# A change to a kernel

A Trainium2 kernel in raw Bass. Each change is traced through the code before it is run; then its result is given, and at the end why.

## The inputs

The reference program's inputs, by name, type and shape:

~~~text
x: float32 [32, 256, 256]
ctx_1024: float32 [32, 77, 256]
L0_attn_in_proj_w: float32 [1160, 256]
L0_attn_conv_w: float32 [512, 4]
L0_attn_conv_b: float32 [512]
L0_attn_A_log: float32 [8]
L0_attn_D_param: float32 [8]
L0_attn_dt_bias: float32 [8]
L0_attn_norm_w: float32 [512]
L0_attn_out_proj_w: float32 [256, 512]
L0_xattn_Wq: float32 [1024, 256]
L0_xattn_bq: float32 [1024]
L0_xattn_Wk: float32 [1024, 256]
L0_xattn_bk: float32 [1024]
L0_xattn_Wv: float32 [1024, 256]
L0_xattn_bv: float32 [1024]
L0_xattn_Wo: float32 [256, 1024]
L0_xattn_bo: float32 [256]
L0_ffn_gate_w: float32 [256, 8]
L0_ffn_w1: float32 [8, 256, 512]
L0_ffn_b1: float32 [8, 512]
L0_ffn_w2: float32 [8, 512, 256]
L0_ffn_b2: float32 [8, 256]
L0_ffn_ln_g: float32 [8, 256]
L0_ffn_ln_b: float32 [8, 256]
~~~

## The kernel

This version passes the check below. Parts that the changes do not touch are left out, as marked.

~~~python
import math
from contextlib import ExitStack
import numpy as np
import concourse.bass as bass
from concourse import mybir
ALU = mybir.AluOpType
ACT = mybir.ActivationFunctionType
AX = mybir.AxisListType
F32 = mybir.dt.float32
F32R = mybir.dt.float32r
U32 = mybir.dt.uint32
P = 128
D = 256
L = 256
KD = D // P
NT = L // P
PEEL = 4
BF16 = mybir.dt.bfloat16
I32 = mybir.dt.int32
E = 8
F = 512
MF = F // P
TOKEN, FIRST, MORE, LESS = D, D + 1, D + 2, D + 3
WIDE = D + 4
class Item:
    def __init__(self, turn, slot, per=2):
        self.turn, self.slot, self.per = turn, slot, per
        self.par = slot % 2
    @property
    def half(self):
        return self.turn * (self.per // 2) + self.slot // 2
    def ago(self, n):
        return Item(self.turn + (self.slot - n) // self.per, (self.slot - n) % self.per, self.per)
    def known(self):
        return isinstance(self.turn, int)
    def value(self):
        return self.per * self.turn + self.slot
    def before(self, n):
        return self.known() and self.value() < n
    def count(self, per, done):
        return self.turn * (self.per * per) + (self.slot * per + done)
class Signals:
    def __init__(self, nc, held):
        self.nc, self.held, self.taken = nc, held, []
# ... lines 45 to 48 left out
        for semaphore in self.taken:
            eng.sem_clear(semaphore)
def run_steps(eng, n, stages, spare=0, per=2, peel=PEEL):
    last = max(lag for _, lag in stages)
    turns = (n - spare - peel) // per
    after = peel + turns * per
    def peeled(s):
        for stage, lag in stages:
            if 0 <= s - lag < n:
                stage(Item(*divmod(s - lag, per), per))
    for s in range(peel):
        peeled(s)
    with eng.Fori(peel // per, peel // per + turns) as turn:
        for slot in range(per):
            for stage, lag in stages:
                stage(Item(turn, slot, per).ago(lag))
    for s in range(after, n + last):
        peeled(s)
def wait_apart(dve, spare, *waits):
    for semaphore, value in waits:
# ... lines 69 to 75 left out
def mixer_phase(nc, n_seq, signals, following, xT, x, x1, w_in, w_out, norm_w, conv_w, conv_b, A_log, D_param, dt_bias, masks):
    H, N_STATE, D_CONV, DI = 8, 64, 4, 512
    HD = DI // H
# ... lines 79 to 82 left out
    with ExitStack() as ctx:
        def sb(name, shape, dt=F32):
            return ctx.enter_context(nc.sbuf_tensor("a_" + name, shape, dt))
        def sem(name):
            return signals.take("a_" + name)
# ... lines 88 to 100 left out
        upto, after, ident = mk[:, 0, :], mk[:, 1, :], mk[:, 2, :]
        spare = sb("spare", [P, 1])
# ... lines 103 to 143 left out
        ve = sb("ve", [P, NT])
# ... lines 145 to 174 left out
        s_xlo, s_cx, s_xd, s_lm, s_t2, s_y, s_ri, s_ve, s_rs = (
# ... lines 176 to 427 left out
        def _(dve):
# ... lines 429 to 446 left out
            def taps(first, end):
                def run(b):
                    if first == 0:
                        dve.wait_ge(s_tap, b.count(1, 1))
                    for k in range(first, end):
                        for m in range(MI):
                            if k:
                                dve.wait_ge(s_conv, b.count(12, 4 * (k - 1) + m + 1))
                            dve.scalar_tensor_tensor(out=conv[:, m, :], in0=xc_pad[:, m, k:k + L],
                                                     scalar=cw[:, m, k:k + 1], in1=conv[:, m, :],
                                                     op0=ALU.mult, op1=ALU.add).then_inc(s_conv, 1)
                return run
# ... lines 459 to 487 left out
            def weigh(c):
                def run(b):
                    dve.wait_ge(s_exp, b.count(NT, c + 1))
                    dve.wait_ge(s_gm, b.count(1, 1))
                    if not b.before(1):
                        dve.wait_ge(s_Y, b.ago(1).count(NT, c + 1))
                    dve.tensor_tensor(mt[:, c, :, :], e_x[:, c, :, :],
                                      g_m[:, 2 * c, :].unsqueeze(1).to_broadcast([P, H, P]), ALU.mult
                                      ).then_inc(s_mt, 1)
                return run
            def silu_conv(b):
# ... lines 499 to 503 left out
            def log_decay(b):
# ... lines 505 to 514 left out
            def residual(b):
# ... lines 516 to 520 left out
                for c in range(NT):
                    dve.scalar_tensor_tensor(out=res[:, c, :], in0=ps_out[:, c, :], scalar=rinv[:, b.par, c:c + 1],
                                             in1=x_f[:, b.par, c, :], op0=ALU.mult, op1=ALU.add).then_inc(s_res, 1)
# ... lines 524 to 527 left out
                wait_apart(dve, spare[0:1, :], (s_st, b.count(NT, NT)), *free)
                for c in range(NT):
                    dve.bn_aggr(mv[:, c, :], st[:, c, :]).then_inc(s_mv, 1)
            def normalise(b):
                dve.wait_ge(s_rs, b.count(1, 1))
                if not b.before(2):
                    dve.wait_ge(s_x1_out[b.par], b.half * 16)
                for c in range(NT):
                    dve.tensor_scalar(x1_t[:, b.par, c, :], res[:, c, :], mv[:, c, 0:1], rstd[:, c:c + 1],
                                      ALU.subtract, ALU.mult).then_inc(s_x1, 1)
            def add_d(b):
                dve.wait_ge(s_xd, b.count(1, 1))
                for c in range(NT):
                    dve.wait_ge(s_Y, b.count(NT, c + 1))
                    if not b.before(1):
                        dve.wait_ge(s_y, b.ago(1).count(NT, NT))
                    dve.tensor_tensor(t1[:, c, :], p01[:, c, :], xd[:, c, :], ALU.add).then_inc(s_t1, 1)
# ... lines 545 to 548 left out
                dve.tensor_tensor(off_r[:, :].rearrange("p (h d) -> p h d", h=H),
                                  p7[:, :].rearrange("p (h d) -> p h d", h=H),
                                  rc[:, 0:H].unsqueeze(2).to_broadcast([P, H, HD]), ALU.mult).then_inc(s_or, 1)
# ... lines 552 to 556 left out
            def x_high_next(b):
                if not (b.known() and b.value() + 1 >= n_seq):
                    x_high(b.ago(-1))
            def prep_once(b):
                if b.before(1):
                    dve.wait_ge(s_load, 16 * N_LOADS)
                    dve.wait_ge(s_whi_a, len(W_PARTS) + 1)
                    dve.tensor_scalar(a_neg[:, :], a_neg[:, :], -1.0, None, ALU.mult).then_inc(s_wprep, 1)
# ... lines 565 to 572 stand in the diff
                pool.wait_ge(s_xhi, b.count(1, 1))
                if not b.before(2):
                    pool.wait_ge(s_bc, b.ago(2).count(1, 1))
                pool.tensor_tensor(xT_lo[:, b.par, :, :], xT_f[:, b.par, :, :], xT_hi[:, b.par, :, :].bitcast(F32),
                                   ALU.subtract).then_inc(s_xlo, 1)
            def scale_x(b):
# ... lines 579 to 582 left out
                pool.tensor_tensor(cx[:, :].rearrange("p (h d) -> p h d", h=H),
                                   x_t[:, 0, :].rearrange("p (h d) -> p h d", h=H),
                                   rc[:, H:2 * H].unsqueeze(2).to_broadcast([P, H, HD]), ALU.mult).then_inc(s_cx, 1)
# ... lines 586 to 601 left out
            def join(b):
                pool.wait_ge(s_t1, b.count(NT, 1))
                if not b.before(2):
                    pool.wait_ge(s_yT, b.ago(2).count(1, 1))
                    pool.wait_ge(s_sq, b.ago(2).count(NT, NT))
                pool.wait_ge(s_zs, b.count(1, 1))
                pool.tensor_tensor(y[:, b.par, 0, :], t1[:, 0, :], zs[:, b.par, 0, :], ALU.mult).then_inc(s_y, 1)
                pool.wait_ge(s_or, b.count(1, 1))
                if not b.before(1):
                    pool.wait_ge(s_y, b.ago(1).count(NT, NT))
                pool.tensor_tensor(t2[:, :], t1[:, 1, :], off_r[:, :], ALU.add).then_inc(s_t2, 1)
                pool.wait_ge(s_t2, b.count(1, 1))
                pool.tensor_tensor(y[:, b.par, 1, :], t2[:, :], zs[:, b.par, 1, :], ALU.mult).then_inc(s_y, 1)
# ... lines 615 to 623 left out
            def inv_std(b):
# ... lines 625 to 627 left out
                pool.tensor_tensor(ve[:, :], mv[:, :, 1], ln_eps[:, :], ALU.add).then_inc(s_ve, 1)
                pool.wait_ge(s_ve, b.count(1, 1))
                if not b.before(1):
                    pool.wait_ge(s_x1, b.ago(1).count(NT, NT))
                pool.tensor_tensor(rstd[:, :], ve[:, :], pow_half[:, 0:NT], ALU.pow).then_inc(s_rs, 1)
# ... lines 633 to 643 left out
        self.item, self.v, self.par = item, v, v % 2
    def ago(self, n):
        back = -((self.v - n) // self.PER)
        return Unit(self.item.ago(back), (self.v - n) % self.PER)
    def before(self, n):
        return self.item.known() and self.item.value() * self.PER + self.v < n
    def count(self, per, done):
        return self.item.count(self.PER * per, self.v * per + done)
# ... lines 652 to 661 left out
class Routing:
    def __init__(self, nc, ctx, n_seq, gate_w, w_parts, slots, lanes):
        def sb(name, shape, dt=F32):
            return ctx.enter_context(nc.sbuf_tensor("r_" + name, shape, dt))
        self.gate_w, self.w_parts, self.slots, self.lanes = gate_w, w_parts, slots, lanes
        self.n_tok = n_seq * L
        self.region = self.n_tok + L
# ... lines 669 to 674 stand in the diff
        self.own = sb("own", [P, self.n_tiles])
        self.free = sb("free", [1, E], I32)
        self.none = sb("none", [P, NT, WIDE])
class AttentionWeights:
# ... lines 679 to 681 left out
    def __init__(self, nc, ctx, signals, wq, bq, wk, bk, wv, bv, wo, bo, masks):
        def sb(name, shape):
            return ctx.enter_context(nc.sbuf_tensor("b_" + name, shape, F32))
# ... lines 685 to 694 left out
    def load(self, sp):
        wq, bq, wk, bk, wv, bv, wo, bo, masks = self.sources
# ... lines 697 to 704 left out
        sp.dma_start(self.mk[:, :, :], masks).then_inc(self.s_c, 16)
def attention_phase(nc, n_seq, signals, done_with, x1, ctxT, x2, weights, routing):
    LK, H, HD = 77, 16, 64
# ... lines 708 to 712 left out
    with ExitStack() as ctx:
        def sb(name, shape, dt=F32):
            return ctx.enter_context(nc.sbuf_tensor("b_" + name, shape, dt))
        def sem(name):
            return signals.take("b_" + name)
# ... lines 718 to 725 left out
        spare = sb("spare", [P, 1])
        pow_half = sb("pow_half", [P, 1])
        ln_eps = sb("ln_eps", [P, 1])
        xa = sb("xa", [P, 2, NT, D])
        xr = sb("xr", [P, 2, NT, D])
# ... lines 731 to 750 left out
        ve = sb("ve", [P, 2])
        rstd = sb("rstd", [P, 2])
        x2_t = sb("x2_t", [P, 2, NT, WIDE])
        gw = sb("gw", [P, KD, E])
        before = sb("before", [P, P], BF16)
# ... lines 756 to 779 left out
        tok = sb("tok", [P, NT])
        stride = sb("stride", [P, NT])
        nobody = sb("nobody", [P, NT])
# ... lines 783 to 799 left out
        s_whi, s_wlo, s_zero = sem("whi"), [sem(f"wlo{i}") for i in range(3)], sem("zero")
        s_xa_in, s_xr_in, s_c_in, s_x2_out = ([sem(f"{n}{i}") for i in range(2)]
# ... lines 802 to 808 left out
        s_clo, s_xrb, s_ve, s_rs = (sem(n) for n in ("clo", "xrb", "ve", "rs"))
# ... lines 810 to 812 left out
        s_held, s_blank, s_none, s_free, s_init = sem("held"), sem("blank"), sem("none"), sem("free"), sem("init")
        s_e0, s_tok, s_next, s_pw, s_we, s_tok0 = (sem(n) for n in ("e0", "tok", "next", "pw", "we", "tok0"))
# ... lines 815 to 834 left out
        def _(sp):
            def rows(a, b):
# ... lines 837 to 839 left out
            def load_xa(b):
                if not b.before(2):
                    sp.wait_ge(s_x, b.ago(2).count(1, 1))
                sp.dma_start(xa[:, b.par, :, :], rows(x1, b)).then_inc(s_xa_in[b.par], 16)
            def load_c(b):
# ... lines 845 to 847 left out
                sp.dma_start(c_f[:, b.par, :, :], ctxT[:, :, bass.ds(b.value() * LK, LK)]).then_inc(s_c_in[b.par], 16)
            def load_xr(b):
                if not b.before(2):
                    sp.wait_ge(s_xrb, b.ago(2).count(1, 1))
                sp.dma_start(xr[:, b.par, :, :], rows(x1, b)).then_inc(s_xr_in[b.par], 16)
            def store(b):
                sp.wait_ge(s_x2, b.count(NT, NT))
                sp.dma_start(rows(x2, b), x2_t[:, b.par, :, 0:D]).then_inc(s_x2_out[b.par], 16)
# ... lines 856 to 864 left out
            def store_part(b):
                sp.wait_ge(s_wlo2, b.count(1, 1))
                sp.dma_start(routing.parts[bass.ds(b.value(), 1), :, :].rearrange("o p n -> (o p) n"),
# ... lines 868 to 872 left out
            sp.dma_start(tok[:, :], routing.lanes).then_inc(s_const, 16)
            run_steps(sp, n_seq, [(load_c, 0), (load_xa_ahead, 0), (load_part, 0), (load_xr, 1), (store_part, 1),
                                  (store, 3)], spare=2, peel=8)
# ... lines 876 to 891 stand in the diff
            def turn_x(b):
                pe.wait_ge(s_xa_in[b.par], b.half * 16 + 16)
# ... lines 894 to 902 left out
            def queries_keys(u):
# ... lines 904 to 906 left out
                if m == 0:
                    pe.wait_ge(s_xhi, b.count(1, 1))
                    pe.wait_ge(s_xlo, b.count(1, 1))
                    pe.wait_ge(s_c_in[b.par], b.half * 16 + 16)
# ... lines 911 to 952 left out
            def turn_p(u):
                pe.wait_ge(s_exp, u.count(1, 1))
                if not u.before(1):
                    prev = u.ago(1)
# ... lines 957 to 1039 left out
        def _(act):
# ... lines 1041 to 1051 left out
            def copy_qk(u):
# ... lines 1053 to 1057 left out
                for i in range(2):
                    half = slice(HD * i, HD * i + HD)
# ... lines 1060 to 1085 left out
            run_steps(act, n_seq, by_unit(
                [(copy_qk, 0, 1), (copy_p_odd, 1, 2), (exps, 0, 2), (o_high, 3, 2)],
                {1: [(copy_x2T(0), 3)], 5: [(x_high, 0)], 6: [(copy_x2T(1), 3)]}), peel=8)
        @block.vector
        def _(dve):
            dve.memset(kz[:, :, :, :, :], 0.0).then_inc(s_zero, 1)
            dve.memset(vv[:, :, :, :], 1.0).then_inc(s_zero, 1)
# ... lines 1093 to 1099 stand in the diff
                split_low(dve, i, hi, lo)
            dve.wait_ge(s_c, 16 * weights.CONSTANTS)
            dve.wait_ge(s_zero, 3)
# ... lines 1103 to 1108 left out
            def c_high(b):
                dve.wait_ge(s_c_in[b.par], b.half * 16 + 16)
# ... lines 1111 to 1113 left out
            def copy_v(half):
                def run(b):
                    dve.wait_ge(s_v, b.count(2, half + 1))
                    if not b.before(2):
                        dve.wait_ge(s_o, b.ago(2).count(8, 8))
                    dve.tensor_tensor(vv[:, b.par, 8 * half:8 * half + 8, 0:HD],
                                      ps_x[0:LK, :].rearrange("p (h d) -> p h d", h=8),
                                      bv_b[0:LK, 512 * half:512 * half + 512].rearrange("p (h d) -> p h d", h=8),
                                      ALU.add).then_inc(s_vc, 1)
                return run
            def subtract_max(u):
                dve.wait_ge(s_s, u.count(1, 1))
                s = ps_s[u.par][:, 0:G * LK].rearrange("p (g k) -> p g k", g=G)
                dve.tensor_reduce(mx[:, u.par, :], s, AX.X, ALU.max).then_inc(s_mx, 1)
# ... lines 1128 to 1151 left out
            def residual(u):
# ... lines 1153 to 1165 left out
            def normalise(u):
# ... lines 1167 to 1215 left out
            def weigh(b):
                dve.wait_ge(s_e2, b.count(1, 1))
                dve.tensor_scalar(e2p[:, :], e2[:, :], 1.0, None, ALU.add).then_inc(s_p1r, 1)
                dve.wait_ge(s_p1r, b.count(2, 1))
                if not b.before(1):
                    dve.wait_ge(s_pw, b.ago(1).count(1, 1))
                dve.reciprocal(wt[:, :, 0], e2p[:, :]).then_inc(s_p1r, 1)
                dve.wait_ge(s_p1r, b.count(2, 2))
                dve.tensor_tensor(wt[:, :, 1], e2[:, :], wt[:, :, 0], ALU.mult).then_inc(s_w2, 1)
                dve.wait_ge(s_w2, b.count(3, 1))
                dve.tensor_copy(x2_t[:, b.par, :, LESS], wt[:, :, 1]).then_inc(s_w2, 1)
                dve.tensor_tensor(x2_t[:, b.par, :, MORE], wt[:, :, 0], wt[:, :, 1], ALU.subtract).then_inc(s_w2, 1)
# ... lines 1228 to 1249 left out
            def tile_table():
                n_tiles, step = routing.n_tiles, iter(range(1, 20))
# ... lines 1252 to 1299 left out
        def _(pool):
            done_with.clear(pool)
            for e in range(E):
                pool.memset(iota_e[:, e:e + 1], float(e)).then_inc(s_init, 1)
                pool.memset(origin[:, e:e + 1], float(e * routing.region))
                pool.memset(base[:, e:e + 1], float(e * routing.region)).then_inc(s_init, 1)
            pool.wait_ge(s_c, 16 * weights.CONSTANTS)
            pool.wait_ge(s_zero, 6)
# ... lines 1308 to 1313 left out
            def add_bo(b):
                pool.wait_ge(s_xr_in[b.par], b.half * 16 + 16)
                if not b.before(2):
                    pool.wait_ge(s_res, b.ago(2).count(NT, NT))
                pool.tensor_tensor(xrb[:, b.par, :, :], xr[:, b.par, :, :],
                                   bo_b[:, :].unsqueeze(1).to_broadcast([P, NT, D]), ALU.add).then_inc(s_xrb, 1)
            def inv_std(u):
# ... lines 1321 to 1324 left out
                pool.tensor_tensor(ve[:, j:j + 1], mv[:, j, 1:2], ln_eps[:, :], ALU.add).then_inc(s_ve, 1)
                pool.wait_ge(s_ve, b.count(NT, j + 1))
                if not b.before(1):
                    pool.wait_ge(s_x2, b.ago(1).count(NT, j + 1))
                pool.tensor_tensor(rstd[:, j:j + 1], ve[:, j:j + 1], pow_half[:, :], ALU.pow).then_inc(s_rs, 1)
            c_low(Item(0, 0))
# ... lines 1331 to 1339 stand in the diff
            def cut_part(b):
                pool.wait_ge(s_wraw[b.par], b.half * 16 + 16)
                if not b.before(2):
                    pool.wait_ge(s_wst[b.par], b.half * 16)
                pool.sem_inc(s_held, 1)
# ... lines 1345 to 1353 left out
            def send(b):
                pool.wait_ge(s_w2, b.count(3, 3))
                pool.wait_ge(s_e0, b.count(1, 1))
                pool.tensor_tensor(pw[:, :, :, :].rearrange("p c n e -> p (c n) e"),
                                   picked[:, :, :, :].rearrange("p c n e -> p (c n) e"),
                                   wt[:, :, :].rearrange("p c n -> p (c n)").unsqueeze(2).to_broadcast([P, 2 * NT, E]),
                                   ALU.mult).then_inc(s_pw, 1)
                if b.before(1):
                    pool.wait_ge(s_const, 16 * 3)
# ... lines 1363 to 1369 stand in the diff
                                   ALU.add).then_inc(s_we, 1)
                pool.wait_ge(s_tok, b.count(1, 1))
                pool.tensor_tensor(tok[:, :], tok[:, :], stride[:, :], ALU.add).then_inc(s_next, 1)
                pool.wait_ge(s_pos, b.count(1, 1))
                pool.wait_ge(s_x2, b.count(NT, NT))
                pool.sem_inc(s_held, 1)
                for c in range(NT):
                    for n in range(2):
                        pool.indirect_dma_start(
                            routing.sent, bass.IndirectOffsetOnAxis(pos[:, b.par, 2 * c + n:2 * c + n + 1], 0),
                            x2_t[:, b.par, c, :], None).then_inc(s_scat[b.par], 16)
            run_steps(pool, n_seq, by_unit(
                [(inv_std, 4, 2)], {1: [(exp_gap, 4)], 3: [(send, 4)], 5: [(c_low_later, 0), (add_bo, 1)],
# ... lines 1383 to 1389 stand in the diff
    X = 4
    with ExitStack() as ctx:
        def sb(name, shape, dt=F32):
            return ctx.enter_context(nc.sbuf_tensor("c_" + name, shape, dt))
        def sem(name):
            return signals.take("c_" + name)
# ... lines 1396 to 1400 left out
        spare = sb("spare", [P, 1])
        pow_half = sb("pow_half", [P, NT])
        xa = sb("xa", [P, X, NT, WIDE])
# ... lines 1404 to 1408 left out
        xb = sb("xb", [P, 2, NT, D])
        yy = sb("yy", [P, NT, D])
        st = sb("st", [P, NT, 6])
        mv = sb("mv", [P, 2, NT, 2])
        ve = sb("ve", [P, 2, NT])
        rs = sb("rs", [P, NT])
        tt = sb("tt", [P, 2, NT, D])
# ... lines 1416 to 1434 stand in the diff
        def first_row(eng, t):
            last = routing.sent.shape[0] - T
            return eng.value_load(routing.table[0:1, 0, bass.ds(t.value(), 1)], min_val=0, max_val=last)
        def tile_rows(a, r):
            return a[bass.ds(r, T), :].rearrange("(c p) d -> p c d", p=P)
        @block.sync
        def _(sp):
            def load(t):
                r, e = first_row(sp, t), expert_of(sp, t)
                if not t.before(X):
                    sp.wait_ge(s_xb, t.ago(X).count(1, 1))
                    sp.wait_ge(s_to, t.ago(X).count(1, 1))
                    sp.wait_ge(s_share, t.ago(X).count(1, 1))
                    sp.wait_ge(s_x, t.ago(X).count(1, 1))
                sp.dma_start(xa[:, t.slot, :, :], tile_rows(routing.sent, r)).then_inc(s_xa_in[t.slot], 16)
# ... lines 1450 to 1452 left out
                sp.dma_start(w1[:, t.par, :, :, :].rearrange("p k h n -> p k (h n)").bitcast(F32),
                             routing.parts[bass.ds(4 * e, KD), :, :].rearrange("k p n -> p k n")
                             ).then_inc(s_w1_in[t.par], 16)
                sp.dma_start(b1_c[:, t.par, :], b1[bass.ds(e, 1), :, :].rearrange("o p m -> (o p) m")
                             ).then_inc(s_w1_in[t.par], 16)
# ... lines 1458 to 1463 left out
            sp.dma_start(ident[:, :], masks[:, 2, :]).then_inc(s_c, 16)
# ... lines 1465 to 1469 left out
            for e in range(E):
                sp.dma_start(rows_b[:, e, :, :], rows[e, 0:2, :].partition_broadcast(P)).then_inc(s_rows, 16)
            run_steps(sp, n_tiles, [(load_ahead, 0)], spare=3, per=X, peel=8)
        @block.tensor
        def _(pe):
# ... lines 1475 to 1500 left out
            def down(t):
# ... lines 1502 to 1505 left out
                if not t.before(2):
                    pe.wait_ge(s_y, t.ago(2).count(NT, NT))
# ... lines 1508 to 1517 left out
        def _(act):
# ... lines 1519 to 1527 left out
            def gelu(t):
                act.wait_ge(s_w1_in[t.par], t.half * 32 + 32)
# ... lines 1530 to 1541 left out
                    act.wait_ge(s_o, t.ago(2).count(1, 1))
                act.activation(h_hi[:, t.par, :], hid[:, :], ACT.Copy).then_inc(s_hhi, 1)
            def scale_out(t):
# ... lines 1545 to 1551 stand in the diff
                last.then_inc(s_os, 1)
            x_high(Item(0, 0, X))
            run_steps(act, n_tiles, [(x_high_next, 0), (scale_out, 3), (gelu, 0), (h_high, 0)], spare=3, per=X, peel=8)
        @block.vector
        def _(dve):
# ... lines 1557 to 1564 left out
            def x_low_next(t):
                if not (t.known() and t.value() + 1 >= n_tiles):
# ... lines 1567 to 1570 left out
                    dve.wait_ge(s_o, t.ago(2).count(1, 1))
                dve.tensor_tensor(h_lo[:, t.par, :], hid[:, :], h_hi[:, t.par, :].bitcast(F32), ALU.subtract
                                  ).then_inc(s_hlo, 1)
# ... lines 1574 to 1585 stand in the diff
            def centre(t):
                e = expert_of(dve, t)
                dve.wait_ge(s_o, t.count(1, 1))
                dve.wait_ge(s_xb, t.count(1, 1))
                if not t.before(1):
                    dve.wait_ge(s_t, t.ago(1).count(NT, NT))
                for c in range(NT):
                    dve.tensor_tensor(yy[:, c, :], ps_o[t.par][:, D * c:D * c + D], xb[:, t.par, c, :], ALU.add
                                      ).then_inc(s_y, 1)
                for c in range(NT):
                    dve.wait_ge(s_y, t.count(NT, c + 1))
                    dve.bn_stats(st[:, c, :], yy[:, c, :]).then_inc(s_st, 1)
                free = [] if t.before(2) else [(s_rs, t.ago(2).count(1, 1))]
                wait_apart(dve, spare[0:1, :], (s_st, t.count(NT, NT)), *free)
# ... lines 1600 to 1602 left out
                dve.tensor_scalar(ve[:, t.par, :], mv[:, t.par, :, 1], LN_E, None, ALU.add).then_inc(s_ve, 1)
                if not t.before(2):
                    dve.wait_ge(s_os, t.ago(2).count(1, 1))
                for c in range(NT):
                    dve.wait_ge(s_mv, t.count(NT, c + 1))
                    dve.scalar_tensor_tensor(out=tt[:, t.par, c, :], in0=yy[:, c, :], scalar=mv[:, t.par, c, 0:1],
                                             in1=rows_b[:, bass.ds(e, 1), 1, :].rearrange("p o d -> p (o d)"),
                                             op0=ALU.subtract, op1=ALU.mult).then_inc(s_t, 1)
# ... lines 1611 to 1614 left out
        def _(pool):
# ... lines 1616 to 1618 left out
            def add_b2(t):
                e = expert_of(pool, t)
                pool.wait_ge(s_xa_in[t.slot], t.turn * 16 + 16)
                if not t.before(2):
                    pool.wait_ge(s_y, t.ago(2).count(NT, NT))
                pool.tensor_tensor(xb[:, t.par, :, :], xa[:, t.slot, :, 0:D],
                                   rows_b[:, bass.ds(e, 1), 0, :].to_broadcast([P, NT, D]), ALU.add).then_inc(s_xb, 1)
            def scale(t):
                pool.wait_ge(s_ve, t.count(1, 1))
                if not t.before(1):
                    pool.wait_ge(s_rw, t.ago(1).count(1, 1))
                pool.tensor_tensor(rs[:, :], ve[:, t.par, :], pow_half[:, :], ALU.pow).then_inc(s_rs, 1)
                pool.wait_ge(s_rs, t.count(1, 1))
                pool.wait_ge(s_share, t.count(1, 1))
                if not t.before(2):
                    pool.wait_ge(s_os, t.ago(2).count(1, 1))
                pool.tensor_tensor(rw[:, t.par, :], rs[:, :], share[:, t.par, :], ALU.mult).then_inc(s_rw, 1)
            def send_back(t):
                pool.wait_ge(s_os, t.count(1, 1))
# ... lines 1638 to 1651 stand in the diff
        def sb(name, shape, dt=F32):
            return ctx.enter_context(nc.sbuf_tensor("d_" + name, shape, dt))
        def sem(name):
            return signals.take("d_" + name)
        X = 4
# ... lines 1657 to 1662 stand in the diff
        spare = sb("spare", [P, 1])
        st = sb("st", [P, NT, 6])
        mv = sb("mv", [P, 2, NT, 2])
        rs = sb("rs", [P, 2, NT])
        nm = sb("nm", [P, 2, NT])
        ve = sb("ve", [P, NT])
        pow_half = sb("pow_half", [P, NT])
        ln_eps = sb("ln_eps", [P, NT])
# ... lines 1671 to 1680 stand in the diff
        def _(sp):
# ... lines 1682 to 1687 stand in the diff
                sp.dma_start(of_seq(out, b), o_t[:, b.slot, :, :]).then_inc(s_o_out[b.slot], 16)
            sp.dma_start(ident[:, :], masks[:, 2, :]).then_inc(s_c, 16)
            sp.dma_start(shift[:, :], rows[:, 2, :]).then_inc(s_c, 16)
            run_steps(sp, n_seq, [(load, 0), (store, 4)], per=X, peel=8)
            for i in range(X):
                sp.wait_ge(s_o_out[i], 16 * (n_seq // X))
        @block.tensor
        def _(pe):
            pe.wait_ge(s_c, 16 * 2)
            def turn_w(b):
                if not b.before(2):
                    pe.wait_ge(s_wT, b.ago(2).count(1, 1))
                for c in range(NT):
                    last = pe.transpose(ps_w[b.par][0:E, P * c:P * c + P],
                                        routing.by_expert[:, b.value() * NT + c, :], ident[:, :])
                last.then_inc(s_w, 1)
# ... lines 1704 to 1710 stand in the diff
            for s in range(n_seq + 1):
                if s < n_seq:
                    turn_w(Item(*divmod(s, X), X))
                if s >= 1:
                    shifts(Item(*divmod(s - 1, X), X))
        @block.scalar
        def _(act):
# ... lines 1718 to 1723 left out
            def normalise(b):
                act.wait_ge(s_nm, b.count(1, 1))
                if not b.before(X):
                    act.wait_ge(s_o_out[b.slot], b.turn * 16)
                for c in range(NT):
                    last = act.activation(o_t[:, b.slot, c, :], yy[:, b.slot, c, :], ACT.Identity,
                                          bias=nm[:, b.par, c:c + 1], scale=rs[:, b.par, c:c + 1])
                last.then_inc(s_ot, 1)
            run_steps(act, n_seq, [(take_w, 0), (normalise, 3)], per=X, peel=8)
        @block.vector
        def _(dve):
            dve.memset(pow_half[:, :], -0.5).then_inc(s_one, 1)
            dve.memset(ln_eps[:, :], LN_EPS).then_inc(s_one, 1)
# ... lines 1737 to 1747 stand in the diff
                free = [] if b.before(2) else [(s_nm, b.ago(2).count(1, 1))]
                wait_apart(dve, spare[0:1, :], (s_st, b.count(NT, NT)), *free)
                for c in range(NT):
                    dve.bn_aggr(mv[:, b.par, c, :], st[:, c, :]).then_inc(s_mv, 1)
            def negate(b):
                dve.wait_ge(s_rs, b.count(1, 1))
                if not b.before(2):
                    dve.wait_ge(s_ot, b.ago(2).count(1, 1))
                dve.scalar_tensor_tensor(out=nm[:, b.par, :], in0=mv[:, b.par, :, 0], scalar=-1.0, in1=rs[:, b.par, :],
                                         op0=ALU.mult, op1=ALU.mult).then_inc(s_nm, 1)
            run_steps(dve, n_seq, [(negate, 2), (centre, 1)], per=X, peel=8)
# ... lines 1759 to 1764 stand in the diff
                    pool.wait_ge(s_rs, b.ago(1).count(1, 1))
                pool.tensor_tensor(ve[:, :], mv[:, b.par, :, 1], ln_eps[:, :], ALU.add).then_inc(s_ve, 1)
                pool.wait_ge(s_ve, b.count(1, 1))
# ... lines 1768 to 1778 stand in the diff
        with ExitStack() as until_d:
            in_b = Signals(nc, until_d)
            with ExitStack() as until_c:
                in_a = Signals(nc, until_c)
                b_weights = AttentionWeights(nc, until_c, in_b, b_wq, b_bq, b_wk, b_bk, b_wv, b_bv, b_wo, b_bo, masks)
# ... lines 1784 to 1790 stand in the diff
    a = {k: np.asarray(v) for k, v in inputs.items()}
    def turned(m):
        return c(m.reshape(-1, KD, P).transpose(2, 1, 0))
    def columns(v):
        return c(np.moveaxis(v.reshape(*v.shape[:-1], -1, P), -1, 0))
# ... lines 1796 to 1803 left out
    parts = c(np.concatenate([w1, w2], axis=1).reshape(4 * E, P, F))
    return {
        "xT": turned(x), "x": c(x), "ctxT": turned(a["ctx_1024"].reshape(-1, D)),
        "a_w_in": c(np.concatenate([z, xc, b_, c_, c_, b_, dt], axis=1)),
        "a_w_out": c(at["out_proj_w"].T), "a_norm_w": columns(at["norm_w"]),
        "a_conv_w": c(at["conv_w"].reshape(-1, P, 4).transpose(1, 0, 2)), "a_conv_b": columns(at["conv_b"]),
        "a_A_log": at["A_log"], "a_D_param": at["D_param"], "a_dt_bias": at["dt_bias"],
        "b_wq": c(xat["Wq"].T), "b_bq": columns(xat["bq"]), "b_wk": c(xat["Wk"].T), "b_bk": columns(xat["bk"]),
# ... lines 1812 to 1818 stand in the diff
def kernel(**inputs):
    import concourse.bacc as bacc
# ... lines 1821 to 1824 left out
    aps = {k: nc.dram_tensor(f"in_{k}", v.shape, mybir.dt.from_np(v.dtype), kind="ExternalInput").ap()
# ... lines 1826 to 1830 left out
~~~

## The check

Each version is built for the chip and then run in the instruction-level simulator with its race detector on. The run must end, and the outputs must be finite and agree with the reference within bounds. A version can fail by a data race, a semaphore race, a deadlock, NaN or inf, wrong values, a read of memory that it has not written, or a refusal by the build. The simulator fills memory that was never written with NaN and refuses most reads of bytes that still belong to an earlier tile. The race detector takes semaphore waits and drains, with what follows from them, as order. Queue order serves between TensorE's matmuls and transposes, except in the row-tile case below; on another engine it does not order a compute instruction's write after an earlier compute instruction's read, whatever the distance. It also counts as data races, when nothing orders them, two engines on one PSUM bank and 32-partition quadrant, reads included; two matmuls from different row tiles of one tiling mode into one bank and quadrant; and two Pool instructions in which different Q7 cores both read or both write the same 16 partitions, the cores being counted from each operand's start partition. A wait on an engine's compute instruction covers its earlier compute instructions. Most reads of SBUF or PSUM bytes last written under another tensor's name are refused, padding included.

## Change 1, to the kernel above

~~~diff
--- before.py
+++ after.py
@@ -565,8 +565,8 @@
                     prep_out()
             run_steps(dve, n_seq, [
                 (prep_once, 0), (x_high_next, 0), (taps(0, 1), 0), (y_low, 2), (gate, 0), (bias_dt, 0), (mask_g, 1),
-                (taps(1, 3), 0), (weigh(0), 1), (weigh(1), 1), (silu_conv, 0), (log_decay, 0), (normalise, 3),
-                (add_d, 1), (residual, 2)], spare=2)
+                (taps(1, 2), 0), (weigh(0), 1), (weigh(1), 1), (taps(2, 3), 0), (normalise, 3), (add_d, 1),
+                (silu_conv, 0), (log_decay, 0), (residual, 2)], spare=2)
         @block.gpsimd
         def _(pool):
             def x_low(b):
@@ -669,6 +669,7 @@
         self.n_tiles = 2 * self.n_tok // L + E - 1
         rows = E * self.region + (E - 1) * L
         self.sent = nc.dram_tensor("sent_scratch", [rows, WIDE], F32).ap()
+        self.made = nc.dram_tensor("made_scratch", [2 * (self.n_tok + L), D], F32).ap()
         self.parts = nc.dram_tensor("parts_scratch", [4 * E, P, 2 * F], F32).ap()
         self.by_expert = sb("by_expert", [P, n_seq * NT, E])
         self.table = sb("table", [1, 2, self.n_tiles], I32)
@@ -876,16 +877,14 @@
             for par in (0, 1):
                 sp.wait_ge(s_x2_out[par], 16 * (n_seq // 2))
                 sp.wait_ge(s_wst[par], 16 * (n_seq // 2))
-            sp.wait_ge(s_none, 2)
-            sp.dma_start(x2[routing.n_tok:routing.n_tok + L, :].rearrange("(c p) d -> p c d", p=P), routing.none[:, :, 0:D]
-                         ).then_inc(s_blank, 16)
+            sp.wait_ge(s_none, 3)
             for i in range(E - 1):
                 sp.dma_start(tile_rows(E * routing.region + L * i), routing.none[:, :, :]).then_inc(s_blank, 16)
             sp.wait_ge(s_free, 1)
             for i in range(E):
                 first = sp.value_load(routing.free[0:1, i:i + 1], min_val=0, max_val=E * routing.region - L)
                 sp.dma_start(tile_rows(first), routing.none[:, :, :]).then_inc(s_blank, 16)
-            sp.wait_ge(s_blank, 16 * 2 * E)
+            sp.wait_ge(s_blank, 16 * (2 * E - 1))
         @block.tensor
         def _(pe):
             pe.wait_ge(s_c, 16 * weights.CONSTANTS)
@@ -1093,7 +1092,7 @@
             dve.memset(pow_half[:, :], -0.5).then_inc(s_zero, 1)
             dve.memset(ln_eps[:, :], LN_EPS).then_inc(s_zero, 1)
             dve.memset(routing.none[:, :, :], 0.0).then_inc(s_none, 1)
-            dve.memset(stride[:, :], float(L)).then_inc(s_zero, 1)
+            dve.memset(stride[:, :], float(2 * L)).then_inc(s_zero, 1)
             dve.memset(ones[:, :], 1.0).then_inc(s_made, 1)
             dve.memset(euler[:, :], math.e).then_inc(s_zero, 1)
             for i, (hi, lo) in enumerate(((wq_hi, wq_lo), (wv_hi, wv_lo))):
@@ -1331,9 +1330,10 @@
             split_low(pool, 2, wo_hi, wo_lo)
             pool.wait_ge(s_const, 16 * 3)
             pool.wait_ge(s_none, 1)
-            pool.tensor_scalar(nobody[:, :], tok[:, :], float(routing.n_tok), None, ALU.add).then_inc(s_tok0, 1)
+            pool.tensor_scalar(nobody[:, :], tok[:, :], float(2 * routing.n_tok), None, ALU.add).then_inc(s_tok0, 1)
             pool.wait_ge(s_tok0, 1)
-            pool.tensor_copy(routing.none[:, :, TOKEN].bitcast(U32), nobody[:, :]).then_inc(s_none, 1)
+            pool.tensor_copy(routing.none[:, :, TOKEN], nobody[:, :]).then_inc(s_none, 1)
+            pool.memset(routing.none[:, :, FIRST], -1.0).then_inc(s_none, 1)
             def c_low_later(b):
                 if not b.before(1):
                     c_low(b)
@@ -1363,7 +1363,7 @@
                 else:
                     pool.wait_ge(s_next, b.ago(1).count(1, 1))
                 pool.sem_inc(s_held, 1)
-                pool.tensor_copy(x2_t[:, b.par, :, TOKEN].bitcast(U32), tok[:, :]).then_inc(s_tok, 1)
+                pool.tensor_copy(x2_t[:, b.par, :, TOKEN], tok[:, :]).then_inc(s_tok, 1)
                 pool.wait_ge(s_pw, b.count(1, 1))
                 pool.sem_inc(s_held, 1)
                 pool.tensor_tensor(routing.by_expert[:, bass.ds(b.value() * NT, NT), :], pw[:, :, 0, :], pw[:, :, 1, :],
@@ -1383,7 +1383,7 @@
                                     6: [(cut_part, 0)]}), peel=8)
             for par in (0, 1):
                 pool.wait_ge(s_scat[par], 16 * 2 * NT * (n_seq // 2))
-def experts_phase(nc, signals, done_with, routing, x2, b1, rows, masks):
+def experts_phase(nc, signals, done_with, routing, b1, rows, masks):
     LN_E = 1e-6
     T = L
     n_tiles = routing.n_tiles
@@ -1416,19 +1416,20 @@
         o_s = sb("o_s", [P, 2, NT, D])
         share = sb("share", [P, 2, NT])
         part = sb("part", [P, 2, NT])
-        to = sb("to", [P, 2, NT], U32)
+        move = sb("move", [P, NT])
+        to = sb("to", [P, X, NT], U32)
         rw = sb("rw", [P, 2, NT])
         ps_h = [ctx.enter_context(nc.psum_tensor(f"c_ps_h{i}", [P, 2, 512], F32)) for i in range(2)]
         ps_o = [ctx.enter_context(nc.psum_tensor(f"c_ps_o{i}", [P, 512], F32)) for i in range(2)]
         ps_x = [ctx.enter_context(nc.psum_tensor(f"c_ps_x{i}", [P, 512], F32)) for i in range(2)]
         s_c, s_one, s_w2, s_rows = (sem(n) for n in ("const", "one", "w2", "rows"))
         s_xa_in = [sem(f"xa_in{i}") for i in range(X)]
-        s_w1_in, s_add = ([sem(f"{n}{i}") for i in range(2)] for n in ("w1_in", "add"))
+        s_w1_in, s_sent = ([sem(f"{n}{i}") for i in range(2)] for n in ("w1_in", "sent"))
         s_x, s_h, s_o = (sem(n) for n in ("x", "h", "o"))
         s_xhi, s_gelu, s_hhi, s_os = (sem(n) for n in ("xhi", "gelu", "hhi", "os"))
         s_xlo, s_hlo, s_y, s_st, s_mv, s_t = (sem(n) for n in ("xlo", "hlo", "y", "st", "mv", "t"))
-        s_xb, s_ve, s_rs, s_rw, s_held, s_to, s_part, s_share = (
-            sem(n) for n in ("xb", "ve", "rs", "rw", "held", "to", "part", "share"))
+        s_xb, s_ve, s_rs, s_rw, s_held, s_to, s_part, s_share, s_move = (
+            sem(n) for n in ("xb", "ve", "rs", "rw", "held", "to", "part", "share", "move"))
         block = ctx.enter_context(nc.Block())
         def expert_of(eng, t):
             return eng.value_load(routing.table[0:1, 1, bass.ds(t.value(), 1)], min_val=0, max_val=E - 1)
@@ -1545,7 +1546,7 @@
                 act.wait_ge(s_rw, t.count(1, 1))
                 act.wait_ge(s_t, t.count(NT, NT))
                 if not t.before(2):
-                    act.wait_ge(s_add[t.par], t.half * (16 * NT))
+                    act.wait_ge(s_sent[t.par], t.half * (16 * NT))
                 for c in range(NT):
                     last = act.activation(o_s[:, t.par, c, :], tt[:, t.par, c, :], ACT.Copy,
                                           scale=rw[:, t.par, c:c + 1])
@@ -1574,12 +1575,18 @@
             def shares(t):
                 dve.wait_ge(s_xa_in[t.slot], t.turn * 16 + 16)
                 if not t.before(2):
-                    dve.wait_ge(s_add[t.par], t.half * (16 * NT))
                     dve.wait_ge(s_rw, t.ago(2).count(1, 1))
-                dve.tensor_copy(to[:, t.par, :], xa[:, t.slot, :, TOKEN].bitcast(U32)).then_inc(s_to, 1)
+                if not t.before(1):
+                    dve.wait_ge(s_to, t.ago(1).count(1, 1))
+                dve.tensor_scalar(move[:, :], xa[:, t.slot, :, FIRST], routing.own[:, bass.ds(t.value(), 1)],
+                                  1.0, ALU.not_equal, ALU.mult).then_inc(s_move, 1)
                 dve.scalar_tensor_tensor(out=part[:, t.par, :], in0=xa[:, t.slot, :, FIRST],
                                          scalar=routing.own[:, bass.ds(t.value(), 1)], in1=xa[:, t.slot, :, MORE],
                                          op0=ALU.is_equal, op1=ALU.mult).then_inc(s_part, 1)
+                dve.wait_ge(s_move, t.count(1, 1))
+                if not t.before(X):
+                    dve.wait_ge(s_sent[t.par], (t.half - 1) * (16 * NT))
+                dve.tensor_tensor(to[:, t.slot, :], move[:, :], xa[:, t.slot, :, TOKEN], ALU.add).then_inc(s_to, 1)
                 dve.wait_ge(s_part, t.count(1, 1))
                 dve.tensor_tensor(share[:, t.par, :], part[:, t.par, :], xa[:, t.slot, :, LESS], ALU.add
                                   ).then_inc(s_share, 1)
@@ -1638,14 +1645,14 @@
                 pool.wait_ge(s_to, t.count(1, 1))
                 if not t.before(1):
                     prev = t.ago(1)
-                    pool.wait_ge(s_add[prev.par], prev.half * (16 * NT) + 16 * NT)
+                    pool.wait_ge(s_sent[prev.par], prev.half * (16 * NT) + 16 * NT)
                 pool.sem_inc(s_held, 1)
                 for c in range(NT):
-                    pool.indirect_dma_start(x2, bass.IndirectOffsetOnAxis(to[:, t.par, c:c + 1], 0), o_s[:, t.par, c, :],
-                                            None, compute_op=ALU.add).then_inc(s_add[t.par], 16)
+                    pool.indirect_dma_start(routing.made, bass.IndirectOffsetOnAxis(to[:, t.slot, c:c + 1], 0),
+                                            o_s[:, t.par, c, :], None).then_inc(s_sent[t.par], 16)
             run_steps(pool, n_tiles, [(add_b2, 1), (send_back, 3), (scale, 2)], spare=3, per=X, peel=8)
             for par in (0, 1):
-                pool.wait_ge(s_add[par], 16 * NT * ((n_tiles + 1 - par) // 2))
+                pool.wait_ge(s_sent[par], 16 * NT * ((n_tiles + 1 - par) // 2))
 def finish_phase(nc, n_seq, signals, routing, x2, rows, masks, out):
     LN_EPS = 1e-5
     with ExitStack() as ctx:
@@ -1657,6 +1664,9 @@
         ident = sb("ident", [P, P])
         shift = sb("shift", [E, D])
         xr = sb("xr", [P, X, NT, D])
+        got = sb("got", [P, X, NT, 2, D])
+        both = sb("both", [P, X, NT, D])
+        y0 = sb("y0", [P, NT, D])
         wT = sb("wT", [E, 2, NT, P])
         yy = sb("yy", [P, X, NT, D])
         o_t = sb("o_t", [P, X, NT, D])
@@ -1671,10 +1681,12 @@
         ps_w = [ctx.enter_context(nc.psum_tensor(f"d_ps_w{i}", [P, 512], F32)) for i in range(2)]
         ps_b = [ctx.enter_context(nc.psum_tensor(f"d_ps_b{i}", [P, 512], F32)) for i in range(2)]
         s_c, s_one, s_ve = sem("const"), sem("one"), sem("ve")
-        s_xr_in, s_o_out = ([sem(f"{n}{i}") for i in range(X)] for n in ("xr_in", "o_out"))
+        s_xr_in, s_got_in, s_o_out = ([sem(f"{n}{i}") for i in range(X)] for n in ("xr_in", "got_in", "o_out"))
+        s_both, s_y0 = sem("both"), sem("y0")
         s_w, s_wT, s_b, s_y, s_st, s_mv, s_rs, s_nm, s_ot = (
             sem(n) for n in ("w", "wT", "b", "y", "st", "mv", "rs", "nm", "ot"))
         block = ctx.enter_context(nc.Block())
+        made = routing.made[0:2 * routing.n_tok, :].rearrange("(t n) d -> t (n d)", n=2)
         def of_seq(a, b):
             return a[bass.ds(b.value() * L, L), :].rearrange("(c p) d -> p c d", p=P)
         @block.sync
@@ -1682,6 +1694,8 @@
             def load(b):
                 if not b.before(X):
                     sp.wait_ge(s_y, b.ago(X).count(NT, NT))
+                sp.dma_start(got[:, b.slot, :, :, :].rearrange("p c n d -> p c (n d)"), of_seq(made, b)
+                             ).then_inc(s_got_in[b.slot], 16)
                 sp.dma_start(xr[:, b.slot, :, :], of_seq(x2, b)).then_inc(s_xr_in[b.slot], 16)
             def store(b):
                 sp.wait_ge(s_ot, b.count(1, 1))
@@ -1704,7 +1718,7 @@
             def shifts(b):
                 pe.wait_ge(s_wT, b.count(1, 1))
                 if not b.before(2):
-                    pe.wait_ge(s_y, b.ago(2).count(NT, NT))
+                    pe.wait_ge(s_y0, b.ago(2).count(NT, NT))
                 for c in range(NT):
                     last = pe.matmul(ps_b[b.par][:, D * c:D * c + D], wT[:, b.par, c, :], shift[:, :], start=True, stop=True)
                 last.then_inc(s_b, 1)
@@ -1737,11 +1751,17 @@
             def centre(b):
                 dve.wait_ge(s_xr_in[b.slot], b.turn * 16 + 16)
                 dve.wait_ge(s_b, b.count(1, 1))
+                if not b.before(1):
+                    dve.wait_ge(s_y, b.ago(1).count(NT, NT))
+                for c in range(NT):
+                    dve.tensor_tensor(y0[:, c, :], ps_b[b.par][:, D * c:D * c + D], xr[:, b.slot, c, :], ALU.add
+                                      ).then_inc(s_y0, 1)
+                dve.wait_ge(s_both, b.count(1, 1))
                 if not b.before(X):
                     dve.wait_ge(s_ot, b.ago(X).count(1, 1))
                 for c in range(NT):
-                    dve.tensor_tensor(yy[:, b.slot, c, :], ps_b[b.par][:, D * c:D * c + D], xr[:, b.slot, c, :], ALU.add
-                                      ).then_inc(s_y, 1)
+                    dve.wait_ge(s_y0, b.count(NT, c + 1))
+                    dve.tensor_tensor(yy[:, b.slot, c, :], y0[:, c, :], both[:, b.slot, c, :], ALU.add).then_inc(s_y, 1)
                 for c in range(NT):
                     dve.wait_ge(s_y, b.count(NT, c + 1))
                     dve.bn_stats(st[:, c, :], yy[:, b.slot, c, :]).then_inc(s_st, 1)
@@ -1759,6 +1779,12 @@
         @block.gpsimd
         def _(pool):
             pool.wait_ge(s_one, 2)
+            def join(b):
+                pool.wait_ge(s_got_in[b.slot], b.turn * 16 + 16)
+                if not b.before(X):
+                    pool.wait_ge(s_y, b.ago(X).count(NT, NT))
+                pool.tensor_tensor(both[:, b.slot, :, :], got[:, b.slot, :, 0, :], got[:, b.slot, :, 1, :], ALU.add
+                                   ).then_inc(s_both, 1)
             def inv_std(b):
                 pool.wait_ge(s_mv, b.count(NT, NT))
                 if not b.before(1):
@@ -1768,11 +1794,11 @@
                 if not b.before(2):
                     pool.wait_ge(s_ot, b.ago(2).count(1, 1))
                 pool.tensor_tensor(rs[:, b.par, :], ve[:, :], pow_half[:, :], ALU.pow).then_inc(s_rs, 1)
-            run_steps(pool, n_seq, [(inv_std, 1)], per=X, peel=8)
+            run_steps(pool, n_seq, [(join, 0), (inv_std, 1)], per=X, peel=8)
 def program(nc, n_seq, xT, x, ctxT, a_w_in, a_w_out, a_norm_w, a_conv_w, a_conv_b, a_A_log, a_D_param, a_dt_bias,
             b_wq, b_bq, b_wk, b_bk, b_wv, b_bv, b_wo, b_bo, c_gate_w, c_w, c_b1, c_rows, masks, slots, lanes, out):
     x1 = nc.dram_tensor("x1_scratch", [n_seq * L, D], F32).ap()
-    x2 = nc.dram_tensor("x2_scratch", [n_seq * L + L, D], F32).ap()
+    x2 = nc.dram_tensor("x2_scratch", [n_seq * L, D], F32).ap()
     with ExitStack() as to_the_end:
         routing = Routing(nc, to_the_end, n_seq, c_gate_w, c_w, slots, lanes)
         in_c, in_d = Signals(nc, to_the_end), Signals(nc, to_the_end)
@@ -1784,7 +1810,7 @@
                 mixer_phase(nc, n_seq, in_a, b_weights, xT, x, x1, a_w_in, a_w_out, a_norm_w, a_conv_w, a_conv_b, a_A_log,
                             a_D_param, a_dt_bias, masks)
                 attention_phase(nc, n_seq, in_b, in_a, x1, ctxT, x2, b_weights, routing)
-            experts_phase(nc, in_c, in_b, routing, x2, c_b1, c_rows, masks)
+            experts_phase(nc, in_c, in_b, routing, c_b1, c_rows, masks)
         finish_phase(nc, n_seq, in_d, routing, x2, c_rows, masks, out)
 def layouts(inputs):
     c = np.ascontiguousarray
@@ -1812,7 +1838,7 @@
         "b_wv": c(xat["Wv"].T), "b_bv": xat["bv"], "b_wo": c(xat["Wo"].T), "b_bo": xat["bo"],
         "c_gate_w": ffn["gate_w"], "c_w": parts, "c_b1": c(np.moveaxis(columns(ffn["b1"]), 1, 0)),
         "c_rows": c(np.stack([ffn["b2"], ffn["ln_g"], ffn["ln_b"]], axis=1)),
-        "lanes": (P * np.arange(NT)[None, :] + np.arange(P)[:, None]).astype(np.float32),
+        "lanes": 2 * (P * np.arange(NT)[None, :] + np.arange(P)[:, None]).astype(np.float32),
         "slots": np.arange(2 * x.shape[0] // L + E - 1, dtype=np.float32),
         "masks": np.stack([row <= col, row > col, row == col], axis=1).astype(np.float32),
     }
~~~

### Trace

1. The hunks in diff order.
- Mixer DVE `run_steps`: `taps(1, 3)` is split in two; `silu_conv` and `log_decay` move behind `normalise` and `add_d`.
- `Routing`: new DRAM `made`, [2*(n_tok+L), D].
- Attention SP: the blanking of x2's pad goes, `s_none` is waited to 3, and the `s_blank` total becomes 16*(2E-1).
- Attention DVE: `stride` becomes 2L. Attention Pool: `nobody` is offset by 2*n_tok, TOKEN is held as float, FIRST of `none` is -1.
- Experts: parameter `x2` goes; `move` is new, `to` gets X slots, `s_add` becomes `s_sent`, the scatter goes plainly to `made`.
- Finish: `got`, `both`, `y0`, `s_got_in`, `s_both`, `s_y0`; a Pool stage `join`; `centre` adds in two stages.
- x2 shrinks to n_seq*L rows; `lanes` doubles.

2. Mixer order. `taps` waits `s_conv` at `b.count(12, 4*(k-1)+m+1)`. For b=0: k=0 gives 1..4, k=1 waits 1..4 and gives 5..8, k=2 waits 5..8 and gives 9..12. Between `taps(1,2)` and `taps(2,3)` stand only other stages, which do not increment `s_conv` in printed lines, so the counts hold. `conv` is not touched by `weigh`, `normalise` or `add_d`.

3. Can the new order block? In step s, `weigh(s-1)` now comes before `taps(2,3)(s)`, and `normalise(s-3)` and `add_d(s-1)` before `silu_conv(s)` and `log_decay(s)`. `weigh` waits `s_exp`, `s_gm`, `s_Y`; `normalise` waits `s_rs(s-3)`; `add_d` waits `s_xd(s-1)` and `s_Y(s-1)`. All belong to older items. A cycle would need another engine to put work on item s, needing the moved stages, ahead of that older work. The stage lists of PE, ACT and Pool in the mixer are left out, so this stays unconfirmed. Printed data flow gives no cycle: `off_r` reads `rc` of item s-1, and running it before `log_decay(s)` only lets the older value be consumed sooner.

4. Blank rows. DVE's memset of `none` gives `s_none`=1. Pool waits 1, writes TOKEN (2) and then FIRST (3). SP waits 3 before the first DMA from `none`. The two Pool writes touch different columns and both follow the full memset through the wait. Each starts at partition 0, so the Q7 cores agree. DMAs onto `s_blank`: E-1=7 plus E=8, which is 15 = 2E-1. The total matches.

5. Token numbers. `lanes` gives 2*(128c+p), at most 510; each sequence adds 512 through `stride`. So TOKEN is 2*token exactly, in fp32. For blanks TOKEN runs from 2*n_tok to 2*n_tok+510. `x2_t` TOKEN and `none` TOKEN are both fp32 now, and the consumer reads `xa[..., TOKEN]` as fp32: no bitcast is left on one side only.

6. Destination. `move` is (FIRST != own)*1.0, so the first expert's copy goes to row 2*token and the second's to 2*token+1. `share` uses the same equality on the same `own`, so weight and row agree. Blanks have FIRST=-1, which no expert number equals, so they go to 2*n_tok+offset+1, at most 2*n_tok+511. `made` has 2*n_tok+512 rows: in bounds. Even for an unforeseen `own` value both choices lie in the pad.

7. Are indices unique in one scatter? Real (token, expert) pairs give distinct rows. Blanks in a tile come from one run of `none` rows, each with its own lane number, so they differ. Different tiles reuse pad rows, but `send_back` waits `s_sent[prev.par]` for the previous tile before it issues. The Trainium skill's DMA page warns that repeated destinations in one DMA, and unordered DMAs on the same bytes, are unsafe; neither arises. The two scatters of c=0 and 1 name disjoint rows.

8. Reuse of `move` and `to`. `move` has one buffer; t waits `s_to` for t-1, whose instruction is its only reader. `to` has four slots. At t=4, half=2, the wait is `s_sent[0]` ≥ 32, all of tile 0. At t=5 it is `s_sent[1]` ≥ 32, tile 1. At t=10, half=5, it is 128: even tiles 0, 2, 4, 6, so tile 6=t-4 has landed. Could tile t-2's engine increments fill that count early? Pool issues t-2 only after t-3 was complete, and t-3 only after t-4 was complete. The count can only be met by t-4. In the loop turn ≥ 2, so `half - 1` is positive.

9. What else hung on the removed wait? The old t-2 wait guarded two-slot `to`; `part` and `share` keep `s_rw(t-2)`, and Pool reads `share` before that increment. `o_s` keeps ACT's wait at `t.half*32`. SP's reload of `xa` waits `s_to` and `s_share`; `s_to` follows the `move` read through `s_move`. DVE's wait is looser than before, so it adds no cycle.

10. Operand legality. `move` takes a [P,1] fp32 pointer and an immediate; `to` is a VectorE add with fp32 SBUF inputs, both starting at partition 0, and a uint32 SBUF output. The values are small integers, exact in fp32. The Trainium skill's DVE page says integer operands are converted and exact below 2^24. No low-precision accumulation appears.

11. Is every byte of `made[0:2*n_tok]` written before the finish phase? Each token has two rows in `sent`; a region holds n_tok+L rows, so none is dropped, and the tile bound 2*n_tok/L+E-1 covers partial tiles. `table` lines are unchanged. Pool ends with `s_sent[par]` at 32*((n_tiles+1-par)//2), all landed. The view `(t n) d -> t (n d)` is contiguous, and row t holds both contributions, matching `got`'s [c, n, d]. x2 needs only n_tok rows, since nothing sends blanks there.

12. Finish buffers. `load(b)` for b≥4 waits `s_y(b-4)` at its full count. That follows DVE's wait on `s_both(b-4)`, hence `join`'s read of `got`, and DVE's waits on `s_y0`, hence the read of `xr`. `join(b)` overwrites `both` after the same `s_y(b-4)`. `y0` is overwritten after `s_y(b-1)`. `yy` keeps `s_ot(b-4)`.

13. PSUM. `shifts(b)` now waits `s_y0(b-2)`, the adds that read `ps_b[b.par]`. At b=2 it waits for 2; at b=3 for 4. No later instruction reads `ps_b`, so the earlier release is sound and no bank is shared by PE and DVE at once.

14. Semaphores per slot: slot 0 sees 16, then 32. The load of b=4 is issued only after `join(0)` waited 16 on `s_got_in[0]`, through `s_both` and `s_y`. `s_both` is incremented only by Pool, `s_y0` only by DVE. No wait can be met by a different set.

15. Finish progress. Pool step s runs `join(s)`, `inv_std(s-1)`; DVE step s runs `negate(s-2)`, `centre(s-1)`. `centre(5)` needs `join(5)`, which needs `s_y(1)` and, on Pool before it, `inv_std(3)`; that needs `centre(3)` and ACT's `normalise(1)`, both older. `negate(4)` before `centre(5)` needs `inv_std(4)`, which follows `join(4)` and `centre(4)`. ACT's `take_w(4)` ahead of `normalise(1)` needs `turn_w(4)`; PE before it runs `shifts(2)`, waiting `s_y0(0)`. No cycle.

16. Growth in finish is 16 KiB for `got`, 8 KiB for `both`, 2 KiB for `y0`, in a phase entered after the attention and experts buffers are released: small against 208 KiB.

17. Weighing. No printed access lacks its order. The riskiest new access is the plain scatter into `made` through four-slot `to`; it is closed by `dve.wait_ge(s_sent[t.par], (t.half - 1) * (16 * NT))` and by Pool's wait for the previous tile. The remaining doubt is a deadlock from the mixer's reordering, whose counterpart queues are left out. The forecast is a pass.

Verdict before the run: it passes the check (chance of passing: 83 in 100).

### Result

The version passed the check. It also gave the right result on a Trainium2 chip.

## Why change 1 passed

A near version failed with a data race:

~~~text
RaceCondition: Single-core race (core 0)
WRITE(made_scratch) without proper synchronization with prior op WRITE(made_scratch) that updates c_sent1 to 1104, but this WRITE only waited on c_sent1 >= 1088 since its last clear or decrement (32 increments before that are not counted). Both are SDMA packets (numbered per (queue, engine) ring, over the whole run, in the order their producers registered them): prior is packet #266 on SWDGE queue 0 (qPoolDynamic) engine 4; current is packet #268 on SWDGE queue 0 (qPoolDynamic) engine 0: different SDMA engines of one queue, and nothing but a waited semaphore orders packets across engines. Reme [cut]
[cut]
~~~

From that version to this one (the hunks that bear on the fault; 9 others are left out):

~~~diff
--- before.py
+++ after.py
@@ -1644,4 +1644,7 @@
                 pool.wait_ge(s_os, t.count(1, 1))
                 pool.wait_ge(s_to, t.count(1, 1))
+                if not t.before(1):
+                    prev = t.ago(1)
+                    pool.wait_ge(s_sent[prev.par], prev.half * (16 * NT) + 16 * NT)
                 pool.sem_inc(s_held, 1)
                 for c in range(NT):
~~~

The riskiest point is two tiles' plain scatters landing on the same rows of `made`. Real rows are disjoint by token and `move`. Blank rows all carry FIRST = -1, so every tile holding blanks sends them to the same pad range, and nothing in the indices separates tiles. What keeps it right is `pool.wait_ge(s_sent[prev.par], prev.half * (16 * NT) + 16 * NT)`.

The near version lacked those three lines. 1104 = 34*32 + 16 is the first scatter of tile 69 (`half` 34). The current write had waited only for 1088 = 34*32. That is what ACT's `o_s` wait for tile 69 gives. Tile 70 is the last one, since `n_tiles` is 71 here. So the pair is likely tiles 69 and 70 on a pad row; the message names no tile or row. With the line, tile 70 waits for 34*32 + 32 = 1120, which covers 1104.

The rule is in the message ("nothing but a waited semaphore orders packets across engines") and in the Trainium skill's DMA page. The kernel before the change had the same wait on `s_add`, there protecting accumulating writes. This version also gave the right result on the chip. The near version on a chip is not run.

The trace in hindsight. The forecast was right. Step 7 decided it: "Different tiles reuse pad rows, but `send_back` waits `s_sent[prev.par]`". That is exactly the line whose absence raced. Step 8 uses the same serial issue to show that tile t-2 cannot fill the count early. Step 3 left the mixer's counterpart queues open; the pass settles that no deadlock arose in the tested run. Steps 7 and 11 also leaned on the left-out table code for how blank runs and tiles are laid out; the pass supports them for the tested inputs.

To carry over. When an accumulating scatter becomes a plain one to rows of its own, check whether filler rows of different tiles still share destinations, and keep the completion wait on the previous tile's scatters if they do.
